# A change to a kernel

A Trainium2 kernel in raw Bass. Each change is traced through the code before it is run; then its result is given, and at the end why.

## The inputs

The reference program's inputs, by name, type and shape:

~~~text
x: float32 [8, 64, 256]
ctx_1024: float32 [8, 1601, 256]
L0_xattn_Wq: float32 [256, 256]
L0_xattn_bq: float32 [256]
L0_xattn_Wk: float32 [256, 256]
L0_xattn_bk: float32 [256]
L0_xattn_Wv: float32 [256, 256]
L0_xattn_bv: float32 [256]
L0_xattn_Wo: float32 [256, 256]
L0_xattn_bo: float32 [256]
L0_attn_Wq: float32 [256, 256]
L0_attn_bq: float32 [256]
L0_attn_Wl: float32 [256, 64]
L0_attn_bl: float32 [64]
L0_attn_Wk: float32 [64, 256]
L0_attn_bk: float32 [256]
L0_attn_Wv: float32 [64, 256]
L0_attn_bv: float32 [256]
L0_attn_Wo: float32 [256, 256]
L0_attn_bo: float32 [256]
L0_ffn_gate_w: bfloat16 [32, 256]
L0_ffn_bias: float32 [32]
L0_ffn_W1: bfloat16 [32, 256, 128]
L0_ffn_W3: bfloat16 [32, 256, 128]
L0_ffn_W2: bfloat16 [32, 128, 256]
L0_ffn_sw1: bfloat16 [128, 256]
L0_ffn_sw3: bfloat16 [128, 256]
L0_ffn_sw2: bfloat16 [256, 128]
L1_xattn_Wq: float32 [256, 256]
L1_xattn_Wkv: float32 [256, 32]
L1_xattn_Wo: float32 [256, 256]
L1_attn_Wqkv: float32 [768, 256]
L1_attn_bqkv: float32 [768]
L1_attn_Wout: float32 [256, 256]
L1_attn_bout: float32 [256]
L1_attn_gamma: float32 [256]
L1_attn_beta: float32 [256]
L1_ffn_Wg: float32 [256, 8]
L1_ffn_bg: float32 [8]
L1_ffn_W1: float32 [8, 256, 1024]
L1_ffn_b1: float32 [8, 1024]
L1_ffn_W2: float32 [8, 1024, 256]
L1_ffn_b2: float32 [8, 256]
~~~

## The kernel

This version passes the check below. Parts that the changes do not touch are left out, as marked.

~~~python
import concourse.bass as bass
from concourse import mybir
from contextlib import ExitStack
F32 = mybir.dt.float32
BF16 = mybir.dt.bfloat16
F16 = mybir.dt.float16
U32 = mybir.dt.uint32
I32 = mybir.dt.int32
ALU = mybir.AluOpType
ACT = mybir.ActivationFunctionType
AX = mybir.AxisListType
P = 128
NB, T, D = 8, 64, 256
TOK = NB * T
TT = TOK // P
C = D // P
H, HD = 16, 16
SCALE = HD ** -0.5
NEG = -3.0e38
EPS = 1e-5
S = 1601
# ... lines 22 to 24 left out
NPART = 6
KQ = NPART * HD
KQ2 = KQ + 2
NH, HS = 2 * NB, 7
# ... lines 29 to 32 left out
E0, E0T, I0, K0, CAP = 32, 33, 128, 4, 256
E1, DH = 8, 1024
XS = 64.0
MORE = TOK // P - 1
# ... lines 37 to 42 stand in the diff
BC_L = 18
BR = {n: D * i for i, n in enumerate(["0x_o", "0a_o", "1a_o", "gamma", "beta"])}
BR_E, BR_G, BR_TOTAL = 5 * D, 5 * D + E0, 5 * D + E0 + E1
CF = {"ident": 0, "vmask": 128, "iota": 132, "power": 260, "spill": 264, "owner": 264 + 256}
CF_TOTAL = 264 + 256 + 7 * MORE
CB = {"ident": 0, "mask": 128, "upper": 640, "ones": 768}
CB_TOTAL = 896
def build(nc, a, out, scratch_x, scratch_y, scratch_g):
    with ExitStack() as ctx:
# ... lines 52 to 64 left out
        xn = sb("xn", [P, TT, D])
        xb = sb("x_plus_bias", [P, TT, D])
        xnT = sb("xnT", [P, C, TOK])
# ... lines 68 to 77 left out
        R1 = sb("region1", [P, 11008])
# ... lines 79 to 88 left out
        used = [0]
        def r2(n, dt=F32):
            at = used[0]
            used[0] += n
            assert used[0] <= 15344
            ap = R2[:, at:at + n]
            return ap if dt == F32 else ap.bitcast(dt)
        kvT_sb = [R1[:, 3 * C * SP + i * 512:3 * C * SP + (i + 1) * 512] for i in range(2)]
        used[0] = 13000
# ... lines 98 to 100 left out
        used[0] = 0
        q_T = r2(C * TOK).rearrange("p (m t) -> p m t", m=C)
        k_Tm = r2(C * 4 * TOK).rearrange("p (m v t) -> p m v t", m=C, v=4)
        v_sm = r2(NB * 8 * 34).rearrange("p (b j n) -> p b j n", b=NB, j=8)
        z = [r2(512) for _ in range(2)]
        pT = [r2(512).rearrange("p (j q) -> p j q", j=4) for _ in range(2)]
        y_sm = r2(TT * D).rearrange("p (t n) -> p t n", t=TT)
        lat = r2(TOK)
        mx = [r2(8) for _ in range(2)]
        rs = [r2(8).rearrange("p (j x) -> p j x", j=4) for _ in range(2)]
        x_beta = r2(TT * D).rearrange("p (t n) -> p t n", t=TT)
# ... lines 112 to 121 stand in the diff
        nm = [r2(4) for _ in range(2)]
        NM = [r2(4, BF16).rearrange("p (q c) -> p q c", c=2) for _ in range(2)]
# ... lines 124 to 129 stand in the diff
        sa = [r2(TOK) for _ in range(2)]
        tb = r2(TOK)
        t2 = [r2(TOK) for _ in range(2)]
        hr = [r2(TOK) for _ in range(2)]
        hp = [[r2(TOK // 2, BF16) for _ in range(3)] for _ in range(4)]
        gT = r2(TOK)
        gb = [r2(TOK) for _ in range(4)]
# ... lines 137 to 142 left out
        g_t = r2(TT * E0).rearrange("p (t e) -> p t e", e=E0)
# ... lines 144 to 149 stand in the diff
        f_i8 = r2(TT * 8, U32).rearrange("p (t e) -> p t e", e=8)
# ... lines 151 to 170 left out
        ps = ctx.enter_context(nc.psum_tensor("ps", [P, 8, 512], F32))
        def bank(i, n=512):
            return ps[:, i, 0:n]
        ident = cf[:, 0:128]
        vmask = cf[:, CF["vmask"]:CF["vmask"] + 4]
        iota = cf[:, CF["iota"]:CF["iota"] + 128]
        ident_b = cb[:, 0:128]
# ... lines 178 to 180 left out
        def w(key, at, n):
            o = W_COLS[key] + at
            return lambda c, lo=0, k=n: wall[:, c, o + lo:o + lo + k]
        def chunks_by(u):
            return min(CH * NH, CH + max(2, 3 * (u + 1)), 20 + -(-CH * (u + 1) // HS))
# ... lines 186 to 189 left out
        def sems(prefix, names):
            return {n: sem(f"{prefix}_{n}") for n in names.split()}
# ... lines 192 to 209 left out
        kv = sems("kv", "proj turn_sb turned raw dup keys_ps keys")
        at = sems("attn", "sc z ex pt_ps pt pv y v0")
        half = [sems(f"half{h}", "var rstd ln bias beta x") for h in range(2)]
# ... lines 213 to 227 left out
                    return b, uses.index(f"{kind}{n}{h}") + 1
# ... lines 229 to 235 stand in the diff
            return 5 if b >= 5 and part else 1
        mq = sems("mq", "neg ln xt_ps xt q_ps qhi qf qs qdup qt_ps qt qt_b a_ps a_max nm row_ps row s_ps exp pv o o_ps y y_ps yt out_ps x")
        m0 = sems("m0", "x_hi x_lo log_ps sig mask pos_ps gate gt_ps gt sel up_a up_b silu t g r hi mid lo down end x gates_out")
        gb_in = [sem(f"gb_in{i}") for i in range(4)]
        w0_in = [sem(f"w0_in{i}") for i in range(4)]
# ... lines 241 to 262 left out
        def _(sp):
# ... lines 264 to 276 left out
            sp.dma_start(brow[:], a["brow"].partition_broadcast(P)).then_inc(brow_in, 16)
# ... lines 278 to 282 left out
            for b in range(3, NB):
                sp.wait_ge(kv["proj"], b - 2)
# ... lines 285 to 289 left out
            for h in range(2):
                sp.wait_ge(half[h]["ln"], SCALED["m0"])
            for n in range(4):
                sp.dma_start(w0[n], a["moe0"][n]).then_inc(w0_in[n], 16)
            sp.wait_ge(m0["gt"], 1)
# ... lines 295 to 305 stand in the diff
                return j if j < E1 else sp.value_load(f_bi[0:1, j - E1:j - E1 + 1], min_val=0, max_val=E1 - 1)
# ... lines 307 to 309 left out
                sp.dma_start(w2_s[j % WSLOTS], w2_v[bass.ds(expert(j), 1)].rearrange("e p k n -> p (e k) n")).then_inc(w2_in[j % WSLOTS], 16)
# ... lines 311 to 317 stand in the diff
            load_w2(1)
# ... lines 319 to 321 left out
            sp.dma_start(b2_s[:, 0:E1, :].rearrange("p j n -> p (j n)"), a["b2row"].partition_broadcast(P)).then_inc(bias_in, 16)
# ... lines 323 to 329 left out
            for j in range(E1, NBLK):
                e = expert(j)
                sp.dma_start(b1_s[:, j:j + 1, :], a["b1"][:, bass.ds(e, 1), :]).then_inc(more_bias_in, 16)
                sp.dma_start(b2_s[:, j, :], a["b2"][bass.ds(e, 1)].partition_broadcast(P)).then_inc(more_bias_in, 16)
# ... lines 334 to 347 left out
        def _(pool):
            def lk(ins):
                link(pool, pool_chain, ins)
# ... lines 351 to 354 left out
            def split_keys(b):
                kf = kvs[b % 2][:, :, 0:16]
                k6 = Ks[b % 2][:, :, 0:KQ].rearrange("p t (g d) -> p t g d", d=HD)
                pool.wait_ge(kv["raw"], b + 1)
                if b >= 2:
                    pool.wait_ge(kv["keys_ps"], 2 * (b - 1))
# ... lines 361 to 367 left out
                pool.tensor_copy(v_ctx[:, b, :, 0:16], kvs[b % 2][:, :, 16:32]).then_inc(kv["dup"], 1)
            roots = [0]
            def root(lo_=0, hi_=TT):
                roots[0] += 1
                pool.wait_ge(var_ready, roots[0])
                lk(pool.tensor_scalar(rstd[:, lo_:hi_], mv[:, lo_:hi_, 1:2], EPS, None, ALU.add))
                pool.tensor_tensor(rstd[:, lo_:hi_], rstd[:, lo_:hi_], cf[:, CF["power"]:CF["power"] + hi_ - lo_].unsqueeze(2), ALU.pow).then_inc(rstd_ready, 1)
# ... lines 375 to 379 left out
            def add_bias(n, h):
# ... lines 381 to 383 left out
                if n == "1a":
                    pool.wait_ge(half[h]["ln"], SCALED["1a"])
                o = BR[n + "_o"]
                pool.tensor_tensor(xb[:, hh], (xn if n == "1a" else x)[:, hh], bc(brow[:, o:o + D].unsqueeze(1), [P, 2, D]),
                                   ALU.add).then_inc(half[h]["bias"], 1)
            def add_beta(h):
                hh = slice(2 * h, 2 * h + 2)
                pool.wait_ge(mq["x"], TT)
                pool.tensor_tensor(x_beta[:, hh], x[:, hh], bc(brow[:, BR["beta"]:BR["beta"] + D].unsqueeze(1), [P, 2, D]),
                                   ALU.add).then_inc(half[h]["beta"], 1)
            for i in range(3):
                pool.memset(ctx_ring[i][:, :, S:SP], 0.0).then_inc(prep, 1)
            for i in range(2):
                pool.memset(Ks[i][:, :, KQ:KQ2], 1.0).then_inc(prep, 1)
# ... lines 398 to 419 left out
            norm_root("m0", 1)
# ... lines 421 to 447 stand in the diff
                    pool.wait_ge(mq["row_ps"], g - 1)
                lk(pool.tensor_copy(NM[g % 2][:, :, 0], nm[g % 2]))
                pool.tensor_tensor(NM[g % 2][:, :, 1], nm[g % 2], NM[g % 2][:, :, 0], ALU.subtract).then_inc(mq["nm"], 1)
# ... lines 451 to 467 left out
            for h in range(2):
                pool.wait_ge(half[h]["ln"], SCALED["m1"])
            pool.wait_ge(m1["zeroed"], 32)
            pool.wait_ge(m1["slot"], 1)
            for t in range(TT):
                pool.indirect_dma_start(
                    out=scratch_x[:, :], out_offset=bass.IndirectOffsetOnAxis(ap=f_si[:, t:t + 1], axis=0),
                    in_=xn[:, t, :], in_offset=None).then_inc(m1["sent"], 16)
# ... lines 476 to 481 left out
            for t in range(TT):
                pool.wait_ge(back[t], 16)
                pool.tensor_tensor(x[:, t, :], x[:, t, :], y_back[:, t, :], ALU.add).then_inc(m1["added"], 1)
        @block.scalar
        def _(act):
            act.dma_start(bcol[:], a["bcol"]).then_inc(bcol_in, 16)
            def kv_projected(b):
                act.wait_ge(kv["proj"], b + 1)
                if b >= 2:
                    act.wait_ge(kv["turned"], b - 1)
                act.activation(kvT_sb[b % 2][0:96, :], ps[0:96, 0, :], ACT.Copy)
                act.activation(kvT_sb[b % 2][96:128, 0:P], ps[96:128, 0, 0:P], ACT.Copy).then_inc(kv["turn_sb"], 2)
            def kv_turned(b):
                act.wait_ge(kv["turned"], b + 1)
                if b >= 2:
                    act.wait_ge(kv["dup"], b - 1)
                src = ps[:, 0, :].rearrange("p (u g n) -> p g u n", u=4, g=4)
                act.activation(kvs[b % 2][:, 0:12, :].rearrange("p (g u) n -> p g u n", g=3), src[:, 0:3], ACT.Copy)
                act.activation(kvs[b % 2][:, 12, :], src[:, 3, 0], ACT.Copy).then_inc(kv["raw"], 1)
            def keys_turned(b, part):
                lo_, n = ((0, 8), (8, 5))[part]
                act.wait_ge(kv["keys_ps"], 2 * b + part + 1)
                act.activation(kT[0:KQ2, b, lo_ * P:(lo_ + n) * P], ps[0:KQ2, keys_bank(b, part), :].bitcast(BF16)[:, 0:n * P],
                               ACT.Copy).then_inc(kv["keys"], 1)
            def norm_turned(n, h):
                b, i = head("X", n, h)
                act.wait_ge(head_ps[b], i)
                act.activation(xnT[:, :, tokens(h)], bank(b).rearrange("p (c t) -> p c t", c=C), ACT.Copy).then_inc(head_read[b], 1)
# ... lines 510 to 528 left out
            def unit_exp(g):
                act.wait_ge(at["z"], g + 1)
                act.activation(z[g % 2], z[g % 2], ACT.Exp, scale=SCALE).then_inc(at["ex"], 1)
            def unit_turned(g):
# ... lines 533 to 535 left out
                act.activation(pT[g % 2], bank(6).rearrange("p (j q) -> p j q", j=4), ACT.Copy).then_inc(at["pt"], 1)
# ... lines 537 to 622 left out
            act.activation(xp[0], xnT[:], ACT.Copy, scale=XS).then_inc(m0["x_hi"], 1)
# ... lines 624 to 626 left out
            act.wait_ge(m0["log_ps"], 1)
# ... lines 628 to 646 stand in the diff
            keys_turned(7, 0)
            keys_turned(7, 1)
            silu(1)
            act.wait_ge(m0["gt_ps"], 1)
            act.activation(gT[0:E0, :], ps[0:E0, 5, :], ACT.Copy).then_inc(m0["gt"], 1)
# ... lines 652 to 686 stand in the diff
            for turn in EARLY_TURNS.values():
# ... lines 688 to 694 stand in the diff
                if g >= 2:
                    act.wait_ge(mq["o_ps"], g - 1)
                act.activation(oT[g % 2], bank(7, P), ACT.Copy).then_inc(mq["o"], 1)
            def y_out(b):
                act.wait_ge(mq["y_ps"], b + 1)
                act.activation(yT[:, :, b * T:(b + 1) * T], ps[:, 6, 256:384].rearrange("p (x q) -> p x q", x=2), ACT.Copy).then_inc(mq["yt"], 1)
# ... lines 701 to 762 left out
        def _(dve):
            def lk(ins):
                link(dve, dve_chain, ins)
            variances = [0]
            def measure(src, lo_=0, hi_=TT):
                for t in range(lo_, hi_):
                    ins = dve.bn_stats(stats[:, t, :], src[:, t, :])
                lk(ins)
                for t in range(lo_, hi_):
                    ins = dve.bn_aggr(mv[:, t, :], stats[:, t, :])
                variances[0] += 1
                ins.then_inc(var_ready, 1)
                return variances[0]
            def scale(src, dst, done, n, lo_=0, hi_=TT):
                dve.wait_ge(rstd_ready, n)
                for t in range(lo_, hi_):
                    ins = dve.tensor_scalar(dst[:, t, :], src[:, t, :], mv[:, t, 0:1], rstd[:, t, :], ALU.subtract, ALU.mult)
                    if done is not None:
                        ins.then_inc(done, 1)
                if done is None:
                    lk(ins)
# ... lines 784 to 919 left out
            dve.scalar_tensor_tensor(out=xp[1], in0=xnT[:], scalar=XS, in1=xp[0], op0=ALU.mult, op1=ALU.subtract).then_inc(m0["x_lo"], 1)
# ... lines 921 to 933 left out
            for k in range(1, K0):
                lk(dve.tensor_tensor(g_t, io, bc(g_f8[:, :, k:k + 1], [P, TT, E0]), ALU.is_equal))
                lk(dve.tensor_tensor(g_m, g_m, g_t, ALU.add))
            dve.tensor_copy(g_mb, g_m).then_inc(m0["mask"], 1)
            lk(dve.tensor_tensor(g_w, g_sc, g_m, ALU.mult))
            lk(dve.tensor_reduce(g_s, g_w, AX.X, ALU.add))
            lk(dve.tensor_scalar(g_s, g_s, 1e-12, None, ALU.max))
            lk(dve.reciprocal(g_s, g_s))
            lk(dve.tensor_tensor(g_w, g_w, bc(g_s, [P, TT, E0]), ALU.mult))
# ... lines 943 to 996 stand in the diff
                    dve.wait_ge(mq["a_ps"], n + 1)
                    if j < CH - 1:
                        ins = dve.tensor_reduce(mp[g % 2][:, j // 3, j % 3:j % 3 + 1], bank(4 + n % 2), AX.X, ALU.max)
                    else:
                        ins = dve.tensor_reduce(mp[g % 2][:, :, 3], bank(4 + n % 2, 4 * REM_AT).rearrange("p (q k) -> p q k", q=4)[:, :, 0:REM],
                                                AX.X, ALU.max)
                    ins.then_inc(mq["a_max"], 1)
                    if j == CH - 1:
                        dve.wait_ge(mq["a_max"], CH * (g + 1))
                        if g >= 2:
                            dve.wait_ge(mq["nm"], g - 1)
                        neg = dve.tensor_reduce(nm[g % 2], mp[g % 2], AX.X, ALU.max, negate=True)
                        if g == 0:
                            lk(neg)
                            lk(dve.tensor_copy(NM[0][:, :, 0], nm[0]))
                            dve.tensor_tensor(NM[0][:, :, 1], nm[0], NM[0][:, :, 0], ALU.subtract).then_inc(mq["nm"], 1)
                        else:
                            neg.then_inc(mq["neg"], 1)
            def outputs(g):
# ... lines 1016 to 1021 left out
                dve.tensor_tensor(yn[b % 2][:, r], o[:, :, 0:16], bc(rc[g % 2].unsqueeze(2), [P, 4, HD]), ALU.mult).then_inc(mq["y"], 1)
# ... lines 1023 to 1029 stand in the diff
                    outputs(u // HS - 1)
            for t in range(TT - 1):
# ... lines 1032 to 1100 left out
            tile_scale(3, 4).then_inc(half[1]["ln"], 1)
# ... lines 1102 to 1163 left out
        def _(pe):
            def keep_clock(n, at):
                for _ in range(n):
                    pe.matmul(bank(at), ident_b, mask_b, start=True, stop=True, skip_group_check=True)
# ... lines 1168 to 1197 left out
            def mm2(dst, lhs, rhs):
                for c in range(C):
                    ins = pe.matmul(dst, lhs(c), rhs(c), start=(c == 0), stop=(c == C - 1))
                return ins
# ... lines 1202 to 1228 left out
            def q_project(n, h):
# ... lines 1230 to 1235 left out
                wq = weights(n, "q")
# ... lines 1237 to 1250 left out
            def k_project(n, h):
                b = take_head("K", n, h)
                src = source(n, h)
                for m in range(C):
                    dst = ps[:, b, m * 256:(m + 1) * 256]
# ... lines 1256 to 1294 left out
            def pair_scores(g):
                n, h, t, _ = unit(g)
# ... lines 1297 to 1341 left out
            def o_project(n, h):
# ... lines 1343 to 1346 left out
                wo = weights(n, "o")
# ... lines 1348 to 1455 left out
            for t in range(TT):
                for k in range(2):
                    for c in range(C):
# ... lines 1459 to 1487 stand in the diff
            keys_turn(6, 0)
            pe.wait_ge(kv["raw"], NB)
            up(0, (1,))
            keys_turn(6, 1)
            up(1, (0,))
            keep_clock(2, 6)
# ... lines 1494 to 1501 left out
            pe.wait_ge(kv["keys"], 2 * NB - 1)
            up(1, (1,))
            pe.wait_ge(kv["keys"], 2 * NB)
            pe.wait_ge(m0["gate"], 1)
            for t in range(TT):
                ins = pe.transpose(ps[0:E0, 5, t * P:(t + 1) * P], g_w[:, t, :], ident)
            ins.then_inc(m0["gt_ps"], 1)
            up(2, (0,))
            pe.wait_ge(m0["gt"], 1)
            select(1)
# ... lines 1512 to 1550 stand in the diff
                    b, r = g // 2, g % 2
                    if j == 0:
                        pe.wait_ge(mq["qt"], 2 * (b // 2) + r + 1)
                    if n == 6:
                        pe.wait_ge(mq["qt_b"], 1)
                    if n >= 2:
                        pe.wait_ge(mq["a_max"], n - 1)
                    at = 4 + n % 2
# ... lines 1559 to 1572 stand in the diff
                pe.wait_ge(mq["nm"], g + 1)
# ... lines 1574 to 1579 left out
                for q in range(4):
                    ins = pe.matmul(ps[KQ:KQ2, 6, q * P:(q + 1) * P], NM[g % 2][:, q, :], ident_b, start=True, stop=True, skip_group_check=True)
                ins.then_inc(mq["row_ps"], 1)
            def scores(u):
# ... lines 1584 to 1588 left out
                    pe.wait_ge(mq["exp"], u - 1)
# ... lines 1590 to 1596 stand in the diff
                g, s_ = u // HS, u % HS
# ... lines 1598 to 1601 left out
                for i, k in enumerate(key_tiles(s_)):
                    rows_ = P if k < KT_N - 1 else K_LAST
                    for c in range(4):
                        ins = pe.matmul(ps[32 * c:32 * c + 32, 7, 0:P], v_ctx[0:rows_, b, k, :],
                                        probs[u % NP_][0:rows_, 512 * i + P * c:512 * i + P * (c + 1)], start=(k == 0), stop=(k == KT_N - 1),
                                        skip_group_check=True)
                ins.then_inc(mq["pv"], 1)
            def turn_out(g):
                pe.wait_ge(mq["o"], g + 1)
                pe.wait_ge(mq["row"], min(g + 2, NH))
                pe.wait_ge(mq["qt"], min(2 * TT, 2 + len(EARLY_TURNS) + sum(at <= (g + 1, 1) for at in QUERY_TURNS)))
                pe.transpose(ps[:, 6, 0:P], oT[g % 2], ident).then_inc(mq["o_ps"], 1)
            def turn_y(b):
                pe.wait_ge(mq["y"], 2 * b + 2)
                pe.transpose(ps[:, 6, 256:384], yn[b % 2].rearrange("p r c d -> p (r c d)"), ident).then_inc(mq["y_ps"], 1)
            def project_out(t):
                pe.wait_ge(mq["yt"], 2 * t + 2)
# ... lines 1619 to 1633 stand in the diff
            for n in range(2 * TT, chunks_by(-1)):
                maxima(n, n + 1)
                if n + 1 in EARLY_TURNS:
                    turn_queries(*EARLY_TURNS[n + 1])
            pe.wait_ge(mq["qf"], TT)
            rows(0)
            keep_clock(2, 7)
# ... lines 1641 to 1704 left out
            for t in (2, 3):
                mm2(bank(3 if t == 2 else 6, D), lambda c: yT[:, c, t * P:(t + 1) * P], lambda c: weights("1a", "o")(c)).then_inc(tail["o"], 1)
# ... lines 1707 to 1752 left out
            def up(j):
                pe.wait_ge(m1["xgt"], j + 1)
                pe.wait_ge(w1_in[j % WSLOTS], 16 * (j // WSLOTS + 1))
                for hh in range(2):
                    if j >= 2:
                        pe.wait_ge(m1["act"], 2 * (j - 2) + hh + 1)
                    for k in range(4 * hh, 4 * hh + 4):
                        ins = mm2(ps[:, (1, 6)[j % 2] + hh, (k % 4) * P:(k % 4 + 1) * P],
                                  lambda c: w1_s[j % WSLOTS][:, c, k * P:(k + 1) * P], lambda c: xgT[j % 2][:, c, :])
                    ins.then_inc(m1["h_ps"], 1)
            def down(j):
                pe.wait_ge(w2_in[j % WSLOTS], 16 * (j // WSLOTS + 1))
                if j >= 2:
                    pe.wait_ge(m1["y"], j - 1)
                for k in range(HC):
                    if k % 4 == 0:
                        pe.wait_ge(m1["act"], 2 * j + k // 4 + 1)
                    ins = pe.matmul(bank(3 + j % 2, D), hT[j % 2][:, k, :], w2_s[j % WSLOTS][:, k, :],
                                    start=(k == 0), stop=(k == HC - 1))
                ins.then_inc(m1["y_ps"], 1)
# ... lines 1773 to 1792 left out
def kernel(**inputs):
# ... lines 1794 to 1797 left out
    cc = _np.ascontiguousarray
# ... lines 1799 to 1857 left out
~~~

## The check

Each version is built for the chip and then run in the instruction-level simulator with its race detector on. The run must end, and the outputs must be finite and agree with the reference within bounds. A version can fail by a data race, a semaphore race, a deadlock, NaN or inf, wrong values, a read of memory that it has not written, or a refusal by the build. The simulator fills memory that was never written with NaN and refuses most reads of bytes that still belong to an earlier tile.

## Change 1, to the kernel above

~~~diff
--- before.py
+++ after.py
@@ -37,6 +37,7 @@
 NBLK = E1 + MORE
 HC = DH // P
 WSLOTS = 4
+SPLIT = 8
 W_COLS = {"0x": 0, "0a": 4 * D, "1x": 6 * D + 64, "1a": 8 * D + 96, "g": 12 * D + 96}
 W_TOTAL = 12 * D + 96 + E1
 BC = {n: 2 * i for i, n in enumerate(["0x_q", "0x_k", "0x_v", "0a_q", "0a_k", "0a_v", "1a_q", "1a_k", "1a_v"])}
@@ -112,10 +113,10 @@
         assert used[0] <= 13000
         un = r2(TT * D).rearrange("p (t n) -> p t n", t=TT)
         used[0] = 0
-        qf = r2(TT * D).rearrange("p (a n) -> p a n", n=HD)
-        q_r1 = r2(TT * D).rearrange("p (a n) -> p a n", n=HD)
-        Qs = r2(TT * H * KQ // 2, BF16).rearrange("p (a n) -> p a n", n=KQ)
-        QT = r2(TT * H * P // 2, BF16).rearrange("p (b h q) -> p b h q", b=NB, h=H)
+        def split_queries():
+            return r2(D).rearrange("p (a n) -> p a n", n=HD), r2(H * KQ // 2, BF16).rearrange("p (a n) -> p a n", n=KQ)
+        qf = [None] + [r2(D).rearrange("p (a n) -> p a n", n=HD) for _ in range(1, TT)]
+        q_r1, Qs = (list(v) for v in zip(*[split_queries() for _ in range(1, TT)]))
         NP_ = 4
         probs = [r2(1024) for _ in range(NP_)]
         mp = [r2(16).rearrange("p (q c) -> p q c", c=4) for _ in range(2)]
@@ -124,6 +125,15 @@
         oT = [r2(128) for _ in range(2)]
         rc = [r2(4) for _ in range(2)]
         yn = [r2(P).rearrange("p (r c d) -> p r c d", r=2, c=4) for _ in range(2)]
+        assert used[0] <= 11248
+        used[0] = 11248
+        QT = r2(TT * H * P // 2, BF16).rearrange("p (b h q) -> p b h q", b=NB, h=H)
+        def at_batch(b):
+            return (b + 6) % NB
+        used[0] = 11248 + 4 * H * T // 2
+        first_split = split_queries()
+        q_r1.insert(0, first_split[0])
+        Qs.insert(0, first_split[1])
         used[0] = 0
         xp = [r2(C * TOK // 2, F16).rearrange("p (c t) -> p c t", c=C) for _ in range(2)]
         w0 = [r2(768 // 2, BF16) for _ in range(4)]
@@ -144,6 +154,17 @@
         g_mb = r2(TT * E0 // 2, BF16).rearrange("p (t e) -> p t e", e=E0)
         g_w = r2(TT * E0).rearrange("p (t e) -> p t e", e=E0)
         g_s = r2(TT).rearrange("p (t e) -> p t e", e=1)
+        assert used[0] <= 11248 + 4 * H * T // 2
+        FULL = E0T - SPLIT
+        w0 += [R1[:, i * 384:(i + 1) * 384].bitcast(BF16) for i in range(SPLIT)]
+        gb += [R1[:, SPLIT * 384 + i * TOK:SPLIT * 384 + (i + 1) * TOK] for i in range(SPLIT)]
+        ITEMS = [(n, 0, TOK) for n in range(FULL)] + [(n, 256 * h, 256 * h + 256) for h in range(2) for n in range(FULL, E0T)]
+        N_I = len(ITEMS)
+        A_LAST = E0T - 1
+        def place(n):
+            return n % 4 if n < FULL else 4 + n - FULL
+        def item(i):
+            return ITEMS[i][0], slice(*ITEMS[i][1:])
         used[0] = 0
         f_lg = r2(TT * 8).rearrange("p (t e) -> p t e", e=8)
         f_v8 = r2(TT * 8).rearrange("p (t e) -> p t e", e=8)
@@ -229,7 +250,7 @@
         def unit(g):
             return ("0x", "0a", "1a")[g // 8], g % 8 // 4, 2 * (g % 8 // 4) + g % 4 // 2, g % 2
         def sum0(t):
-            return ps[:, (6, 7, 4, 4)[t], (t == 3) * D:(t == 3) * D + D]
+            return ps[:, (6, 5, 7, 7)[t], (t == 3) * D:(t == 3) * D + D]
         def tokens(h):
             return slice(256 * h, 256 * h + 256)
         def keys_bank(b, part):
@@ -295,11 +316,13 @@
             sp.dma_start(scratch_g, gT[0:E0, :]).then_inc(m0["gates_out"], 16)
             sp.wait_ge(m0["gates_out"], 16)
             for n in range(1, E0T):
+                if n == FULL:
+                    sp.wait_ge(kv["proj"], NB)
                 if n >= 4:
                     sp.wait_ge(m0["down"], n - 3)
-                    sp.dma_start(w0[n % 4], a["moe0"][n]).then_inc(w0_in[n % 4], 16)
+                    sp.dma_start(w0[place(n)], a["moe0"][n]).then_inc(w0_in[n % 4], 16)
                 if n > 2:
-                    sp.dma_start(gb[n % 4], scratch_g[n - 1:n, :].partition_broadcast(P)).then_inc(gb_in[n % 4], 16)
+                    sp.dma_start(gb[place(n)], scratch_g[n - 1:n, :].partition_broadcast(P)).then_inc(gb_in[n % 4], 16)
             w1_v = a["w1"].rearrange("e (c p) n -> e p c n", p=P)
             w2_v = a["w2"].rearrange("e (k p) n -> e p k n", p=P)
             def expert(j):
@@ -311,7 +334,7 @@
             def store(lo_, hi_):
                 sp.wait_ge(m1["y"], hi_)
                 sp.dma_start(scratch_y[lo_ * P:hi_ * P, :].rearrange("(j p) n -> p j n", p=P), y_f[:, lo_:hi_, :]).then_inc(stored, 16)
-            sp.wait_ge(m0["end"], 3)
+            sp.wait_ge(m0["end"], 2)
             load_w1(0)
             load_w2(0)
             load_w1(1)
@@ -421,27 +444,33 @@
             split_keys(5)
             split_keys(6)
             split_keys(7)
-            for n in range(E0T):
-                pool.wait_ge(m0["hi"], n + 1)
-                if n >= 2:
-                    pool.wait_ge(m0["lo"], n - 1)
-                pool.tensor_tensor(hr[n % 2], t2[n % 2], hp[n % 4][0], ALU.subtract).then_inc(m0["r"], 1)
-            root(0, 1)
-            root(1, TT)
-            for t in range(TT):
-                a_ = slice(t * H, (t + 1) * H)
-                Qg = Qs[:, a_, :].rearrange("p a (g d) -> p a g d", d=HD)
+            def queries_split(t):
+                Qg = Qs[t].rearrange("p a (g d) -> p a g d", d=HD)
                 pool.wait_ge(mq["qf" if t else "qhi"], t + 1)
                 if t:
-                    lk(pool.tensor_tensor(q_r1[:, a_, :], qf[:, a_, :], Qg[:, :, 0], ALU.subtract))
+                    lk(pool.tensor_tensor(q_r1[t], qf[t], Qg[:, :, 0], ALU.subtract))
                     pool.tensor_copy(Qg[:, :, 1], Qg[:, :, 0])
-                    lk(pool.tensor_copy(Qg[:, :, 2], q_r1[:, a_, :]))
-                    pool.tensor_tensor(Qg[:, :, 4], q_r1[:, a_, :], Qg[:, :, 2], ALU.subtract)
+                    lk(pool.tensor_copy(Qg[:, :, 2], q_r1[t]))
+                    pool.tensor_tensor(Qg[:, :, 4], q_r1[t], Qg[:, :, 2], ALU.subtract)
                     pool.tensor_copy(Qg[:, :, 3], Qg[:, :, 0])
                 else:
                     pool.tensor_copy(Qg[:, :, 3], Qg[:, :, 0])
                     pool.wait_ge(mq["qs"], 1)
                 pool.tensor_copy(Qg[:, :, 5], Qg[:, :, 2]).then_inc(mq["qdup"], 1)
+            for i in range(N_I):
+                c = item(i)[1]
+                pool.wait_ge(m0["hi"], i + 1)
+                if i >= 2:
+                    pool.wait_ge(m0["lo"], i - 1)
+                pool.tensor_tensor(hr[i % 2][:, c], t2[i % 2][:, c], hp[i % 4][0][:, c], ALU.subtract).then_inc(m0["r"], 1)
+                if i == A_LAST + 4:
+                    root(0, 1)
+                if i == A_LAST + 5:
+                    root(1, 2)
+            queries_split(0)
+            root(2, TT)
+            for t in range(1, TT):
+                queries_split(t)
             for g in range(1, NH):
                 pool.wait_ge(mq["neg"], g)
                 if g >= 2:
@@ -628,19 +657,22 @@
             act.activation(g_sc, bank(4, TT * E0).rearrange("p (t e) -> p t e", e=E0), ACT.Exp, scale=-1.0 / XS).then_inc(m0["sig"], 1)
             keys_turned(5, 1)
             kv_turned(7)
-            def silu(n):
-                act.wait_ge(m0["up_a"], n + 1)
-                if n >= 2:
-                    act.wait_ge(m0["t"], n - 1)
-                act.activation(sa[n % 2], bank(2 + n % 2), ACT.Silu, scale=1.0 / XS).then_inc(m0["silu"], 1)
-            def mid(n):
-                act.wait_ge(m0["r"], n + 1)
-                act.activation(hp[n % 4][1], hr[n % 2], ACT.Copy).then_inc(m0["mid"], 1)
-            def hi(n):
-                act.wait_ge(m0["g"], n + 1)
-                if n >= 4:
-                    act.wait_ge(m0["down"], n - 3)
-                act.activation(hp[n % 4][0], t2[n % 2], ACT.Copy).then_inc(m0["hi"], 1)
+            def silu(i):
+                c = item(i)[1]
+                act.wait_ge(m0["up_a"], i + 1)
+                if i >= 2:
+                    act.wait_ge(m0["t"], i - 1)
+                act.activation(sa[i % 2][:, c], bank(2 + i % 2)[:, c], ACT.Silu, scale=1.0 / XS).then_inc(m0["silu"], 1)
+            def mid(i):
+                c = item(i)[1]
+                act.wait_ge(m0["r"], i + 1)
+                act.activation(hp[i % 4][1][:, c], hr[i % 2][:, c], ACT.Copy).then_inc(m0["mid"], 1)
+            def hi(i):
+                c = item(i)[1]
+                act.wait_ge(m0["g"], i + 1)
+                if i >= 4:
+                    act.wait_ge(m0["down"], i - 3)
+                act.activation(hp[i % 4][0][:, c], t2[i % 2][:, c], ACT.Copy).then_inc(m0["hi"], 1)
             keys_turned(6, 0)
             keys_turned(6, 1)
             silu(0)
@@ -652,35 +684,36 @@
             hi(0)
             mid(0)
             hi(1)
-            for n in range(2, E0T):
-                silu(n)
-                mid(n - 1)
-                hi(n)
-            mid(E0T - 1)
-            act.wait_ge(mq["xt_ps"], 1)
-            act.activation(xnT[:, :, 0:P], ps[:, 6, 0:256].rearrange("p (c q) -> p c q", c=C), ACT.Copy).then_inc(mq["xt"], 1)
+            for i in range(2, N_I):
+                silu(i)
+                mid(i - 1)
+                hi(i)
+                if i == A_LAST + 7:
+                    act.wait_ge(mq["xt_ps"], 1)
+                    act.activation(xnT[:, :, 0:P], ps[:, 6, 0:256].rearrange("p (c q) -> p c q", c=C), ACT.Copy).then_inc(mq["xt"], 1)
             def scaled_queries(t):
                 act.wait_ge(mq["q_ps"], t + 1)
-                q_ps = bank((7, 6, 7, 0)[t], D).rearrange("p (h d) -> p h d", h=H)
+                q_ps = bank((4, 6, 7, 0)[t], D).rearrange("p (h d) -> p h d", h=H)
                 if t == 0:
-                    act.mul(Qs[:, 0:H, 0:HD], q_ps, SCALE).then_inc(mq["qhi"], 1)
+                    act.mul(Qs[0][:, :, 0:HD], q_ps, SCALE).then_inc(mq["qhi"], 1)
                     act.wait_ge(mq["qhi"], 1)
-                    act.activation(Qs[:, 0:H, HD:2 * HD], Qs[:, 0:H, 0:HD], ACT.Copy).then_inc(mq["qf"], 1)
+                    act.activation(Qs[0][:, :, HD:2 * HD], Qs[0][:, :, 0:HD], ACT.Copy).then_inc(mq["qf"], 1)
                     return
-                act.mul(qf[:, t * H:(t + 1) * H, :], q_ps, SCALE)
-                act.mul(Qs[:, t * H:(t + 1) * H, 0:HD], q_ps, SCALE).then_inc(mq["qf"], 1)
+                act.mul(qf[t], q_ps, SCALE)
+                act.mul(Qs[t][:, :, 0:HD], q_ps, SCALE).then_inc(mq["qf"], 1)
             def queries_turned(t, h8, at):
                 act.wait_ge(mq["qt_ps"], 2 * t + h8 + 1)
-                act.activation(QT[0:KQ, 2 * t:2 * t + 2, 8 * h8:8 * h8 + 8, :].rearrange("p b h q -> p h b q"),
+                act.activation(QT[0:KQ, at_batch(2 * t):at_batch(2 * t) + 2, 8 * h8:8 * h8 + 8, :].rearrange("p b h q -> p h b q"),
                                ps[0:KQ, at, :].bitcast(BF16).rearrange("p (h b q) -> p h b q", h=8, b=2), ACT.Copy).then_inc(mq["qt"], 1)
             scaled_queries(0)
+            mid(N_I - 1)
+            act.wait_ge(mq["qt_ps"], 1)
+            act.activation(QT[0:KQ, at_batch(0):at_batch(0) + 2, 0:4, :].rearrange("p b h q -> p h b q"),
+                           ps[0:KQ, 5, 0:256].bitcast(BF16).rearrange("p (h b q) -> p h b q", h=4, b=2), ACT.Copy).then_inc(mq["qt"], 1)
+            queries_turned(0, 1, 3)
             for c in range(C):
                 act.wait_ge(mq["xt_ps"], 2 + c)
                 act.activation(xnT[:, c, P:TOK], bank(c, TOK - P), ACT.Copy).then_inc(mq["xt"], 1)
-            act.wait_ge(mq["qt_ps"], 1)
-            act.activation(QT[0:KQ, 0:2, 0:4, :].rearrange("p b h q -> p h b q"),
-                           ps[0:KQ, 2, 0:256].bitcast(BF16).rearrange("p (h b q) -> p h b q", h=4, b=2), ACT.Copy).then_inc(mq["qt"], 1)
-            queries_turned(0, 1, 3)
             for t in range(1, TT):
                 scaled_queries(t)
             act.activation(exp_warm[:], xnT[:, 0, 0:1], ACT.Exp)
@@ -688,7 +721,7 @@
                 queries_turned(*turn)
             def row(g):
                 act.wait_ge(mq["row_ps"], g + 1)
-                act.activation(QT[KQ:KQ2, g // 2, 8 * (g % 2):8 * (g % 2) + 8, :],
+                act.activation(QT[KQ:KQ2, at_batch(g // 2), 8 * (g % 2):8 * (g % 2) + 8, :],
                                ps[KQ:KQ2, 6, :].rearrange("p (h q) -> p h q", h=8), ACT.Copy).then_inc(mq["row"], 1)
             def sums_out(g):
                 act.wait_ge(mq["pv"], HS * (g + 1))
@@ -943,54 +976,62 @@
             dve.wait_ge(m0["pos_ps"], 1)
             dve.scalar_tensor_tensor(out=g_w, in0=ps[:, 4, 128:256].rearrange("p (t e) -> p t e", e=E0),
                                      scalar=float(CAP), in1=g_w, op0=ALU.is_lt, op1=ALU.mult).then_inc(m0["gate"], 1)
-            def lo(n):
-                dve.wait_ge(m0["mid"], n + 1)
-                dve.tensor_tensor(hp[n % 4][2], hr[n % 2], hp[n % 4][1], ALU.subtract).then_inc(m0["lo"], 1)
-            for n in range(E0T):
-                dve.wait_ge(m0["silu"], n + 1)
-                dve.wait_ge(m0["up_b"], n + 1)
-                if n >= 1:
-                    dve.wait_ge(m0["g"], n)
-                dst = tb if n else t2[0]
-                ins = dve.scalar_tensor_tensor(out=dst, in0=bank(n % 2), scalar=1.0 / XS, in1=sa[n % 2],
+            def lo(i):
+                c = item(i)[1]
+                dve.wait_ge(m0["mid"], i + 1)
+                dve.tensor_tensor(hp[i % 4][2][:, c], hr[i % 2][:, c], hp[i % 4][1][:, c], ALU.subtract).then_inc(m0["lo"], 1)
+            Qg = Qs[0].rearrange("p a (g d) -> p a g d", d=HD)
+            q_ps = bank(4, D).rearrange("p (h d) -> p h d", h=H)
+            for i in range(N_I):
+                n, c = item(i)
+                dve.wait_ge(m0["silu"], i + 1)
+                dve.wait_ge(m0["up_b"], i + 1)
+                if i >= 1:
+                    dve.wait_ge(m0["g"], i)
+                dst = tb if i else t2[0]
+                ins = dve.scalar_tensor_tensor(out=dst[:, c], in0=bank(i % 2)[:, c], scalar=1.0 / XS, in1=sa[i % 2][:, c],
                                                op0=ALU.mult, op1=ALU.mult)
                 ins.then_inc(m0["t"], 1)
-                dve.wait_ge(m0["t"], n + 1)
-                if n == 0:
+                dve.wait_ge(m0["t"], i + 1)
+                if i == 0:
                     dve.nop().then_inc(m0["g"], 1)
                 else:
-                    if n >= 2:
-                        dve.wait_ge(m0["r"], n - 1)
+                    if i >= 2:
+                        dve.wait_ge(m0["r"], i - 1)
                     if n <= 2:
                         dve.wait_ge(m0["sel"], n)
                     else:
                         dve.wait_ge(gb_in[n % 4], 16 * (n // 4 + (n % 4 == 3)))
-                    dve.tensor_tensor(t2[n % 2], bank(3 + n) if n <= 2 else gb[n % 4], tb, ALU.mult).then_inc(m0["g"], 1)
-                if n >= 1:
-                    lo(n - 1)
-            lo(E0T - 1)
-            dve.wait_ge(m0["end"], 1)
-            dve.tensor_tensor(x[:, 0, :], sum0(0), x[:, 0, :], ALU.add).then_inc(m0["x"], 1)
-            dve.wait_ge(m0["x"], 1)
-            first = measure(x, 0, 1)
-            dve.wait_ge(m0["end"], 2)
-            dve.tensor_tensor(x[:, 1, :], sum0(1), x[:, 1, :], ALU.add).then_inc(m0["x"], 1)
-            dve.wait_ge(m0["end"], 3)
-            dve.tensor_tensor(x[:, 2:4, :], bank(4).rearrange("p (t n) -> p t n", t=2), x[:, 2:4, :], ALU.add).then_inc(m0["x"], 2)
-            dve.wait_ge(m0["x"], TT)
-            rest = measure(x, 1, TT)
-            scale(x, xn, mq["ln"], first, 0, 1)
-            scale(x, xn, mq["ln"], rest, 1, TT)
-            Qg = Qs[:, 0:H, :].rearrange("p a (g d) -> p a g d", d=HD)
-            q_ps = bank(7, D).rearrange("p (h d) -> p h d", h=H)
+                    dve.tensor_tensor(t2[i % 2][:, c], bank(3 + n) if n <= 2 else gb[place(n)][:, c], tb[:, c], ALU.mult).then_inc(m0["g"], 1)
+                if i >= 1:
+                    lo(i - 1)
+                if i == A_LAST + 3:
+                    dve.wait_ge(m0["end"], 1)
+                    dve.tensor_tensor(x[:, 0, :], sum0(0), x[:, 0, :], ALU.add).then_inc(m0["x"], 1)
+                    dve.wait_ge(m0["x"], 1)
+                    norms = [measure(x, 0, 1)]
+                if i == A_LAST + 4:
+                    dve.wait_ge(m0["down"], A_LAST + 1)
+                    dve.tensor_tensor(x[:, 1, :], sum0(1), x[:, 1, :], ALU.add).then_inc(m0["x"], 1)
+                    dve.wait_ge(m0["x"], 2)
+                    norms.append(measure(x, 1, 2))
+                if i == A_LAST + 5:
+                    scale(x, xn, mq["ln"], norms[0], 0, 1)
+                if i == A_LAST + 6:
+                    scale(x, xn, mq["ln"], norms[1], 1, 2)
             dve.wait_ge(mq["qhi"], 1)
             dve.scalar_tensor_tensor(Qg[:, :, 2], q_ps, SCALE, Qg[:, :, 0], ALU.mult, ALU.subtract).then_inc(mq["qs"], 1)
-            lk(dve.scalar_tensor_tensor(q_r1[:, 0:H, :], q_ps, SCALE, Qg[:, :, 0], ALU.mult, ALU.subtract))
+            lk(dve.scalar_tensor_tensor(q_r1[0], q_ps, SCALE, Qg[:, :, 0], ALU.mult, ALU.subtract))
             dve.wait_ge(mq["qs"], 1)
-            dve.tensor_tensor(Qg[:, :, 4], q_r1[:, 0:H, :], Qg[:, :, 2], ALU.subtract).then_inc(mq["qs"], 1)
+            dve.tensor_tensor(Qg[:, :, 4], q_r1[0], Qg[:, :, 2], ALU.subtract).then_inc(mq["qs"], 1)
+            lo(N_I - 1)
             dve.wait_ge(mq["qt_ps"], 1)
-            dve.tensor_copy(QT[0:KQ, 0:2, 4:8, :].rearrange("p b h q -> p h b q"),
+            dve.tensor_copy(QT[0:KQ, at_batch(0):at_batch(0) + 2, 4:8, :].rearrange("p b h q -> p h b q"),
                             ps[0:KQ, 6, 0:256].bitcast(BF16).rearrange("p (h b q) -> p h b q", h=4, b=2)).then_inc(mq["qt_b"], 1)
+            dve.wait_ge(m0["end"], 2)
+            dve.tensor_tensor(x[:, 2:4, :], bank(7).rearrange("p (t n) -> p t n", t=2), x[:, 2:4, :], ALU.add).then_inc(m0["x"], 2)
+            dve.wait_ge(m0["x"], TT)
+            norms.append(measure(x, 2, TT))
             def maxima(lo_, hi_):
                 for n in range(lo_, hi_):
                     g, j = n // CH, n % CH
@@ -1023,7 +1064,9 @@
             def add_out(t):
                 dve.wait_ge(mq["out_ps"], t + 1)
                 dve.tensor_tensor(x[:, t, :], bank(4 + t % 2, D), x[:, t, :], ALU.add).then_inc(mq["x"], 1)
-            maxima(0, chunks_by(-1))
+            maxima(0, 1)
+            scale(x, xn, mq["ln"], norms[2], 2, TT)
+            maxima(1, chunks_by(-1))
             for u in range(NH * HS):
                 maxima(chunks_by(u - 1), chunks_by(u))
                 if u >= HS and u % HS == 2:
@@ -1459,29 +1502,50 @@
                         ins = pe.matmul(ps[:, 4, t * E0:(t + 1) * E0], xp[k][:, c, t * P:(t + 1) * P], gate_w[:, c, :],
                                         start=(k == 0 and c == 0), stop=(k == 1 and c == 1), skip_group_check=True)
             ins.then_inc(m0["log_ps"], 1)
-            def up(n, halves_=(0, 1)):
-                wn = w0[n % 4]
+            def up(i, halves_=(0, 1)):
+                n, cc = item(i)
+                wn = w0[place(n)]
                 pe.wait_ge(w0_in[n % 4], 16 * (n // 4 + 1))
-                if n >= 2:
-                    pe.wait_ge(m0["t"], n - 1)
+                if i >= 2:
+                    pe.wait_ge(m0["t"], i - 1)
                 for part in halves_:
                     for c in range(C):
                         for k in range(2):
-                            ins = pe.matmul(bank(n % 2 if part else 2 + n % 2), wn[:, c * 256 + part * 128:c * 256 + part * 128 + 128], xp[k][:, c, :],
-                                            start=(c == 0 and k == 0), stop=(c == 1 and k == 1))
+                            ins = pe.matmul(bank(i % 2 if part else 2 + i % 2)[:, cc], wn[:, c * 256 + part * 128:c * 256 + part * 128 + 128],
+                                            xp[k][:, c, cc], start=(c == 0 and k == 0), stop=(c == 1 and k == 1))
                     ins.then_inc(m0["up_b" if part else "up_a"], 1)
             def select(n):
                 pe.matmul(bank(3 + n), bc(ident[0:E0, n - 1:n], [E0, P]), gT[0:E0, :], start=True, stop=True,
                           skip_group_check=True).then_inc(m0["sel"], 1)
-            def down(n):
-                pe.wait_ge(m0["lo"], n + 1)
-                if n == 0:
+            def down(i):
+                n, cc = item(i)
+                pe.wait_ge(m0["lo"], i + 1)
+                if i == 0:
                     pe.wait_ge(m0["g"], 2)
-                for t in range(TT):
+                for t in range(cc.start // P, cc.stop // P):
                     for k in range(3):
-                        ins = pe.matmul(sum0(t), hp[n % 4][k][:, t * P:(t + 1) * P], w0[n % 4][:, 512:768],
-                                        start=(n == 0 and k == 0 and t < 3), stop=False, skip_group_check=True)
+                        ins = pe.matmul(sum0(t), hp[i % 4][k][:, t * P:(t + 1) * P], w0[place(n)][:, 512:768],
+                                        start=(i == 0 and k == 0 and t < 3), stop=(i == A_LAST and k == 2), skip_group_check=True)
+                    if i == A_LAST and t == 0:
+                        ins.then_inc(m0["end"], 1)
                 ins.then_inc(m0["down"], 1)
+            wq, wo = w("1x", 0, D), w("1x", D + 32, D)
+            def queries(t):
+                pe.wait_ge(mq["xt"], 3 if t else 1)
+                if t == 1:
+                    pe.wait_ge(mq["qt_b"], 1)
+                mm2(bank((4, 6, 7, 0)[t], D), lambda c: xnT[:, c, t * P:(t + 1) * P], lambda c: wq(c)).then_inc(mq["q_ps"], 1)
+            def turn_queries(t, h8, at):
+                if t == 0:
+                    pe.wait_ge(mq["qs"], 2)
+                    pe.wait_ge(mq["qf"], 1)
+                else:
+                    pe.wait_ge(mq["qt"], 2 * t + h8 if at == 6 else 2)
+                pe.wait_ge(mq["qdup"], t + 1)
+                for i in range(8):
+                    to, j = (6, i - 4) if (t, h8) == (0, 0) and i >= 4 else (at, i)
+                    ins = pe.transpose(ps[0:KQ, to, :].bitcast(BF16)[:, j * P:(j + 1) * P], Qs[t][:, 8 * h8 + i, :], ident_b)
+                ins.then_inc(mq["qt_ps"], 1)
             keys_turn(5, 1)
             kv_turn(7)
             up(0, (0,))
@@ -1512,39 +1576,31 @@
             select(2)
             up(2, (1,))
             down(0)
-            for n in range(3, E0T):
-                up(n)
-                down(n - 2)
-            down(E0T - 2)
+            for i in range(3, FULL + 2):
+                up(i)
+                down(i - 2)
+            up(FULL + 2)
+            for i in range(FULL + 3, N_I):
+                up(i)
+                down(i - 3)
+                if i == A_LAST + 7:
+                    pe.wait_ge(mq["ln"], 1)
+                    for c in range(C):
+                        ins = pe.transpose(ps[:, 6, c * P:(c + 1) * P], xn[:, 0, c * P:(c + 1) * P], ident)
+                    ins.then_inc(mq["xt_ps"], 1)
+            down(N_I - 3)
+            queries(0)
+            down(N_I - 2)
+            pe.wait_ge(m0["x"], 2)
+            pe.wait_ge(m0["t"], N_I - 1)
+            turn_queries(0, 0, 5)
+            turn_queries(0, 1, 3)
             for k, part in enumerate(("hi", "mid", "lo")):
-                pe.wait_ge(m0[part], E0T)
-                for t in range(TT):
-                    ins = pe.matmul(sum0(t), hp[(E0T - 1) % 4][k][:, t * P:(t + 1) * P], w0[(E0T - 1) % 4][:, 512:768],
+                pe.wait_ge(m0[part], N_I)
+                for t in (2, 3):
+                    ins = pe.matmul(sum0(t), hp[(N_I - 1) % 4][k][:, t * P:(t + 1) * P], w0[place(E0T - 1)][:, 512:768],
                                     start=False, stop=(k == 2), skip_group_check=True)
-                    if k == 2 and t != 2:
-                        ins.then_inc(m0["end"], 1)
-            wq, wo = w("1x", 0, D), w("1x", D + 32, D)
-            keep_clock(14, 5)
-            pe.wait_ge(mq["ln"], 1)
-            for c in range(C):
-                ins = pe.transpose(ps[:, 6, c * P:(c + 1) * P], xn[:, 0, c * P:(c + 1) * P], ident)
-            ins.then_inc(mq["xt_ps"], 1)
-            def queries(t):
-                pe.wait_ge(mq["xt"], 3 if t else 1)
-                if t == 1:
-                    pe.wait_ge(mq["qt_b"], 1)
-                mm2(bank((7, 6, 7, 0)[t], D), lambda c: xnT[:, c, t * P:(t + 1) * P], lambda c: wq(c)).then_inc(mq["q_ps"], 1)
-            def turn_queries(t, h8, at):
-                if t == 0:
-                    pe.wait_ge(mq["qs"], 2)
-                    pe.wait_ge(mq["qf"], 1)
-                else:
-                    pe.wait_ge(mq["qt"], 2 * t + h8 if at == 6 else 2)
-                pe.wait_ge(mq["qdup"], t + 1)
-                for i in range(8):
-                    to, j = (6, i - 4) if (t, h8) == (0, 0) and i >= 4 else (at, i)
-                    ins = pe.transpose(ps[0:KQ, to, :].bitcast(BF16)[:, j * P:(j + 1) * P], Qs[:, t * H + 8 * h8 + i, :], ident_b)
-                ins.then_inc(mq["qt_ps"], 1)
+            ins.then_inc(m0["end"], 1)
             def maxima(lo_, hi_):
                 for n in range(lo_, hi_):
                     g, j = n // CH, n % CH
@@ -1559,14 +1615,14 @@
                     if j < CH - 1:
                         h, c = 8 * r + 2 * (j // 3), j % 3
                         for i in range(4):
-                            ins = pe.matmul(ps[32 * i:32 * i + 32, at, :], QT[0:KQ, b, h + i // 2, 32 * (i % 2):32 * (i % 2) + 32],
+                            ins = pe.matmul(ps[32 * i:32 * i + 32, at, :], QT[0:KQ, at_batch(b), h + i // 2, 32 * (i % 2):32 * (i % 2) + 32],
                                             kT[0:KQ, b, 512 * c:512 * c + 512], start=True, stop=True, skip_group_check=True)
                     else:
                         for q in range(4):
                             for i in range(4):
                                 h = 8 * r + 2 * q + i // 2
                                 ins = pe.matmul(ps[32 * i:32 * i + 32, at, q * REM_AT:q * REM_AT + REM],
-                                                QT[0:KQ, b, h, 32 * (i % 2):32 * (i % 2) + 32],
+                                                QT[0:KQ, at_batch(b), h, 32 * (i % 2):32 * (i % 2) + 32],
                                                 kT[0:KQ, b, REM0:S], start=True, stop=True, skip_group_check=True)
                     ins.then_inc(mq["a_ps"], 1)
             def rows(g):
@@ -1590,7 +1646,7 @@
                 for i, k in enumerate(key_tiles(s_)):
                     for c in range(4):
                         ins = pe.matmul(ps[32 * c:32 * c + 32, 2 * (u % 2) + i, :], kT[0:KQ2, b, k * P + 32 * c:k * P + 32 * c + 32],
-                                        QT[0:KQ2, b, 8 * r:8 * r + 8, :].rearrange("p h q -> p (h q)"), start=True, stop=True,
+                                        QT[0:KQ2, at_batch(b), 8 * r:8 * r + 8, :].rearrange("p h q -> p (h q)"), start=True, stop=True,
                                         skip_group_check=True)
                 ins.then_inc(mq["s_ps"], 1)
             def values(u):
@@ -1619,15 +1675,12 @@
                 if t >= 2:
                     pe.wait_ge(mq["x"], t - 1)
                 mm2(bank(4 + t % 2, D), lambda c: yT[:, c, t * P:(t + 1) * P], lambda c: wo(c)).then_inc(mq["out_ps"], 1)
-            queries(0)
+            maxima(0, 2)
             pe.wait_ge(mq["ln"], TT)
             for c in range(C):
                 for t in range(1, TT):
                     ins = pe.transpose(ps[:, c, (t - 1) * P:t * P], xn[:, t, c * P:(c + 1) * P], ident)
                 ins.then_inc(mq["xt_ps"], 1)
-            turn_queries(0, 0, 2)
-            turn_queries(0, 1, 3)
-            maxima(0, 2)
             for t in range(1, TT):
                 queries(t)
                 maxima(2 * t, 2 * t + 2)
~~~

### Trace

1. Hunks in order.
   - `SPLIT = 8`.
   - The R2 layout: `qf`, `q_r1` and `Qs` become per-tile lists, `QT` moves to 11248, and `first_split` sits at 13296.
   - `w0` and `gb` gain eight R1 slots each, with `ITEMS`, `place` and `item`.
   - `sum0` banks go from (6,7,4,4) to (6,5,7,7).
   - SP: DMA targets go through `place`, with a `kv["proj"]` wait. `end` is awaited at 2.
   - Pool: the roots move into the item loop, and `queries_split` is new.
   - ACT: `silu`, `mid` and `hi` run per item. `xt` moves into the loop, and query 0 now uses bank 4.
   - DVE: per-item loop, norm steps interleaved, `maxima(0, 1)` before the last `scale`.
   - PE: `up` and `down` run per item with a lag of 2 and then 3. `queries` and `turn_queries` move earlier, only t=2,3 remain in the tail, and `QT` is indexed by `at_batch`.

2. Counts. `FULL` = 33 − 8 = 25, so `ITEMS` has 25 whole items, 8 first halves and 8 second halves: `N_I` = 41. `A_LAST` = 32 is expert 32's first half. `place` gives 0..3, then 4..11, and both `w0` and `gb` have 12 entries. All indices are in range.

3. Space, in fp32 words. The three later splits take 3·256 + 3·1024 = 3840, and `probs` 4096 makes 7936. The small tiles (32+8+8+256+8+256) bring it to 8504, under 11248. `QT` is 4·16·128/2 = 4096, ending at 15344, exactly the bound asserted by `r2`. The R1 additions take 8·384 + 8·512 = 7168 words, inside 11008.

4. Does early `QT` overlap live MoE buffers? The item buffers run xp 1024, w0 1536, sa 1024, tb 512, t2 1024, hr 1024, hp 3072, gT 512, gb 2048, so `gb` ends at 11776. The g tiles follow, under `assert used[0] <= 11248 + 4 * H * T // 2` = 13296. Batches 0 and 1 go to slots 6 and 7, words 14320..15344, and `first_split` is 13296..14320. These are disjoint from the MoE buffers. What lies at 13000 onward (lines 98 to 100) is left out, so its reuse cannot be checked here.

5. PSUM banks, first trips. Which other users do the new `sum0` banks have? Bank 5 has `gt_ps`, written by PE and read by ACT before `m0["gt"]`; PE waits `pe.wait_ge(m0["gt"], 1)` before `select(1)`, so that use is closed. Then `select(n)` writes `bank(3 + n)`: `select(1)` bank 4, `select(2)` bank 5. DVE reads them in `dve.tensor_tensor(t2[i % 2][:, c], bank(3 + n) if n <= 2 else ...)` at items 1 and 2.

6. PE order here is `select(1)`, `select(2)`, `up(2, (1,))`, `down(0)`. `down(0)` waits `m0["lo"]` ≥ 1 and, for i == 0, `pe.wait_ge(m0["g"], 2)`. It then writes t=0 to bank 6, t=1 to bank 5 with `start=True` on k=0, and t=2,3 to bank 7.

7. Is item 2's read of bank 5 finished by then? DVE's sequence is: item 0's t and nop (g=1); item 1's t, read of bank 4 (g=2) and `lo(0)` (lo=1); item 2's t, `wait sel 2`, read of bank 5 (g=3) and `lo(1)`. So g ≥ 2 and lo ≥ 1 are both satisfied before item 2's multiply. The value that would cover bank 5 is g = 3, and nothing `down(0)` waits for reaches it.

8. Could another wait on the path close this? `up(2, (1,))` waits only t ≥ 1 and `w0_in`. `up(3)`, which needs t ≥ 2, comes after `down(0)`. Item 2's t itself needs `up_b` ≥ 3, incremented by `up(2, (1,))` immediately before `down(0)`, so when PE reaches `down(0)` DVE still has item 2's t and then its bank 5 read ahead. Printed lines 1509 to 1511 join directly to the hunk, so no unseen wait sits between. In the old code `sum0` used banks 6, 7 and 4, and g ≥ 2 covered bank 4; bank 5 is new.

9. Consequence. PE writes `ps[:, 5, 0:256]` while DVE may be reading the whole of bank 5 as the gate row. This is both an unordered overwrite and the same bank and quadrants from two engines, which the Trainium skill's PSUM page says is not arbitrated and must be guarded by semaphore. The old gate could also be lost before it is read.

10. Remaining places: deadlock around the interleaved norm. DVE at i=35 waits `end` 1, from `down(32)`, issued at PE i=35 after `up(35)`; it needs lo 33, given at DVE i=33. Pool's `root(0, 1)` at i=36 follows `r` 37, so `lo(36)` at DVE i=37 is fed before `scale` waits for it. ACT at i=39 waits `xt_ps`, after PE's `down(36)` (lo 37, available) and `ln` 1 from DVE i=37. These advance.

11. The tail. PE's `queries(0)` needs `xt` 1, then `down(39)` needs lo 40, from DVE i=40. ACT issues `scaled_queries(0)` before `mid(40)`, and DVE issues both `qs` steps before `lo(40)`. Pool's `qdup` needs `qs` 1 and `qf` does not depend on it. PE's turn waits are met before the final hi/mid/lo loop. No cycle appears.

12. Late bank reuse. Transposes into bank 5 wait `m0["x"]` ≥ 2, after `sum0(1)` was read. Bank 3 waits t ≥ 40, past item 39. Bank 4 goes from the query read to `maxima`, which waits `qt` 1, itself behind `qs` 2. `maxima` n=1 in bank 5 follows that same ACT read. Those hold.

13. Weighing: one fault is found, early in the MoE loop. `down(0)` overwrites bank 5 without a wait for g = 3. No wait orders that pair on any schedule, so the race detector is expected to report it before any wrong value could be compared. The forecast is a data race on PSUM bank 5 between PE's `down(0)` and DVE's item 2 gate multiply.

Verdict before the run: it fails with a data race (chance of passing: 5 in 100).

### Result

The version failed with a data race.

~~~text
PsumBankConflict: PSUM bank conflict (core 0): DVE READ(ps) and the earlier PE WRITE(ps) both use PSUM bank 5, partitions 0-31, and nothing orders them: the earlier instruction is PE instruction #664 and engine DVE is only synchronized with PE instructions through #658.
Prior Instruction I-4553 :  PE Matmult out=[dt.float32@ps_set+2560:[[4096, 128], [1, 256]]] in=[dt.bfloat16@region2_set+2560:[[30688, 128], [1, 256]], dt.bfloat16@region2_set+13440:[[30688, 128], [1, 128]]] start_tensor_calc=False stop_tensor_calc=False tile_size=(128, 128) tile_position=(0, 0) 
Current Instruction I-2354 : DVE TensorTensor wait:S[m0_sel]>=2 out=[dt.float32@region2_set+4096:[[15344, 128], [1, 512]]] in=[dt.float32@ps_set+2560:[[4096, 128], [1, 512]], dt.float32@region2_set+3584:[[15344, 128], [1, 512]]] op=AluOpType.mult  update:S[m0_g]++1
~~~

## Trying a fix

Step 7 found this. Offset 2560 is bank 5; PE #664 is `down(0)`'s t=1, k=2 matmul, and the DVE read waiting `m0_sel` at 2 is item 2's multiply. `sum0`'s new bank needs `down(0)` to wait for that multiply's increment, g = 3.

~~~diff
--- before.py
+++ after.py
@@ -1522,5 +1522,5 @@
                 pe.wait_ge(m0["lo"], i + 1)
                 if i == 0:
-                    pe.wait_ge(m0["g"], 2)
+                    pe.wait_ge(m0["g"], 3)
                 for t in range(cc.start // P, cc.stop // P):
                     for k in range(3):
~~~

Waiting for g = 3 puts every `down(0)` write after DVE's bank 5 read. No cycle appears: item 2 needs both halves of `up(2)`, `select(2)` and r = 1, all issued without `down(0)`. The fourth g increment needs `up(3)`, later on PE. No space or bank changes. The remaining risk is a later fault hidden by this one, such as R1 reuse or the left-out tiles at 13000; the printed late waits otherwise hold. Chance of passing: 84 in 100.

The patched version passed the check.

The run confirms that a wait for g = 3 ends the bank 5 race and brings neither deadlock nor a second fault in the simulator; the patched version was not run on a chip. The patch cures the fault. It also holds back t = 0, which writes bank 6. A wait for g = 3 placed before t = 1 would order bank 5 as well (not run); t = 2 and 3, which write bank 7, come after t = 1 on PE either way.

## Why change 1 failed

The deciding rule is the PSUM page's in the Trainium skill: guard by bank × quadrant, because the hardware does not arbitrate. Before the change `sum0` used banks 6, 7 and 4, and bank 4's read at item 1 is the second `g`, which the wait covered. A run on a chip could go wrong too: a collision error, or gate values overwritten before they are read (not run).

The trace in hindsight. Steps 5 to 8 decided it, and step 13's forecast of the race held; no comparison of values is shown for the failing version. Step 1 is loose in "the roots move into the item loop": `root(0, 1)` and `root(1, 2)` stand in it, but `root(2, TT)` comes after it.

Step 5 passes over users of bank 5, such as `return 5 if b >= 5 and part else 1` in `keys_bank`; PE's wait for `kv["keys"]` at `2 * NB` comes before `down(0)` and closes that one. Step 4 left the tiles from `13000` on unseen. The patched version keeps the change's banks and layout, and its pass bears out the deadlock, tail and late reuse readings of steps 10 to 12, in the simulator.

To carry over. When an accumulator moves to another PSUM bank, list the other engines' last accesses to that bank and check that the first write is ordered after each of them, by a wait of its own or through other waits. The count that protected the old bank may not reach them.
